# A change to a kernel

A Trainium2 kernel in Tile for eight cores. Each change is traced through the code before it is run; then its result is given, and at the end why.

## The inputs

From the reference program:

~~~python
kernel_name = 'mk_conv_seq_d1_conv_nhwc512_08b3f2'
_drawn_inputs = setup_float32
def setup_float32(seed: int = 0):
    np.random.seed(seed)
    _w = jnp.asarray
    def _rec_inputs():
        import jax
        import jax.numpy as jnp
        _gk = jax.random.key(0)
        x = 7.22e-05 + 1 * jax.random.normal(jax.random.fold_in(_gk, 1), (16, 32, 32, 512), jnp.float32)
        return x
    x = _rec_inputs()
    def _L0_conv_setup():
        import jax, jax.numpy as jnp
        import numpy as np
        CH = 512
        HEADS = 8
        HEAD_CH = 64
        HIDDEN = HEADS * HEAD_CH
        GROUPS = 32
        EPS = 1e-05
        def group_norm(x, scale, offset):
            b, h, w, c = x.shape
            xg = x.reshape(b, h, w, GROUPS, c // GROUPS)
            mean = jnp.mean(xg, axis=(1, 2, 4), keepdims=True)
            var = jnp.var(xg, axis=(1, 2, 4), keepdims=True)
            xg = (xg - mean) * jax.lax.rsqrt(var + EPS)
            return xg.reshape(b, h, w, c) * scale + offset
        key = jax.random.key(0)
        ks = jax.random.split(key, 6)
        x = jax.random.normal(ks[0], (16, 32, 32, CH), dtype=jnp.float32)
        gn_scale = jnp.ones((CH,), dtype=jnp.float32)
        gn_offset = jnp.zeros((CH,), dtype=jnp.float32)
        w_qkv = jax.random.normal(ks[1], (CH, 3 * HIDDEN), dtype=jnp.float32) * 0.02
        w_out = jax.random.normal(ks[2], (HIDDEN, CH), dtype=jnp.float32) * 0.02
        b_out = jax.random.normal(ks[3], (CH,), dtype=jnp.float32) * 0.02
        return {'x': x, 'gn_scale': gn_scale, 'gn_offset': gn_offset, 'w_qkv': w_qkv, 'w_out': w_out, 'b_out': b_out}
    _L0_conv_all = _L0_conv_setup()
    _L0_conv_in = {k: v for k, v in _L0_conv_all.items() if k in ('gn_scale', 'gn_offset', 'w_qkv', 'w_out', 'b_out', )}
    del _L0_conv_all
    return {
        "x": x,
        "L0_conv_gn_scale": _L0_conv_in["gn_scale"],
        "L0_conv_gn_offset": _L0_conv_in["gn_offset"],
        "L0_conv_w_qkv": _L0_conv_in["w_qkv"],
        "L0_conv_w_out": _L0_conv_in["w_out"],
        "L0_conv_b_out": _L0_conv_in["b_out"],
    }
def setup_float32(seed=0):
    import zlib
    import numpy as np
    out = dict(_drawn_inputs(seed))
    spreads = {'L0_conv_gn_scale': (1.0, 0.6), 'L0_conv_gn_offset': (0.0, 0.742)}
    factors = {'L0_conv_b_out': 3.014}
    for name, (base, spread) in spreads.items():
        noise = np.random.default_rng([zlib.crc32(name.encode()), seed]).standard_normal(out[name].shape)
        drawn = base * np.exp(spread * noise) if base else spread * noise
        out[name] = jnp.asarray(drawn.astype(out[name].dtype))
    for name, factor in factors.items():
        out[name] = (out[name] * factor).astype(out[name].dtype)
    return out
def setup_inputs():
    return {k: jnp.asarray(v).astype(jnp.bfloat16) for k, v in setup_float32(0).items()}
~~~

## The kernel

This version passes the check below.

~~~python
import numpy as np
import ml_dtypes
import concourse.bass as bass
import concourse.tile as tile
import concourse.replica_groups as rg
from concourse import mybir
from concourse.libnrt import PhysicalAddress
BF = mybir.dt.bfloat16
F32 = mybir.dt.float32
AF = mybir.ActivationFunctionType
ALU = mybir.AluOpType
ENG = mybir.EngineType
EPS = 1e-5
def input_shard_spec():
    return {"x": (("core_a", "core_b", "hbm"), None, None, None)}
def kernel(tc, ins, outs):
    nc = tc.nc
    x = ins["x"].rearrange("b h w c -> (b h w) c")
    out = outs[0].rearrange("b h w c -> (b h w) c")
    wqkv = ins["L0_conv_w_qkv"]
    wout = ins["L0_conv_w_out"]
    ident_d = nc.inline_tensor(np.eye(128).astype(ml_dtypes.bfloat16), name="ident_d")
    grp = np.kron(np.eye(8), np.ones((16, 16))) / 16.0
    grp_d = nc.inline_tensor(grp.astype(np.float32), name="grp_d")
    sends = [(0, 4), (4, 8), (8, 12), (12, 13), (13, 14), (14, 15), (15, 16)]
    recv = [nc.dram_tensor(f"recv{i}", [8, (b - a) * 128, 512], BF) for i, (a, b) in enumerate(sends)]
    import contextlib
    with contextlib.ExitStack() as es:
        sp = es.enter_context(tc.sbuf_pool(name="sp", bufs=1))
        pp = es.enter_context(tc.sbuf_pool(name="pp", bufs=8))
        wk = es.enter_context(tc.sbuf_pool(name="wk", bufs=2))
        pS = es.enter_context(tc.psum_pool(name="pS", bufs=3))
        pA = es.enter_context(tc.psum_pool(name="pA", bufs=1))
        pM = es.enter_context(tc.psum_pool(name="pM", bufs=1))
        ident = sp.tile([128, 128], BF, name="ident")
        grpm = sp.tile([128, 128], F32, name="grpm")
        ones = sp.tile([128, 64], BF, name="ones")
        nhalf = sp.tile([128, 4], F32, name="nhalf")
        xn = [sp.tile([128, 8, 512], BF, name=f"xn{i}") for i in range(2)]
        xT = [sp.tile([128, 4, 1024], BF, name=f"xT{i}") for i in range(2)]
        w = sp.tile([128, 4, 1536], BF, name="w")
        wo = sp.tile([128, 4, 512], BF, name="wo")
        bb = sp.tile([128, 512], BF, name="bb")
        gsc = sp.tile([128, 2, 4], BF, name="gsc")
        QT = [[sp.tile([128, 1024], BF, name=f"QT{i}{p}") for p in range(4)] for i in range(2)]
        KT = [[sp.tile([128, 1024], BF, name=f"KT{i}{p}") for p in range(4)] for i in range(2)]
        V = [[sp.tile([128, 512], BF, name=f"V{i}{t}") for t in range(8)] for i in range(2)]
        aT = [[sp.tile([128, 1024], BF, name=f"aT{i}{p}") for p in range(4)] for i in range(2)]
        ot = [sp.tile([128, b - a, 512], BF, name=f"ot{i}") for i, (a, b) in enumerate(sends)]
        nc.sync.dma_start(out=ident[:], in_=ident_d[:])
        for q in range(4):
            nc.sync.dma_start(
                out=xn[0][:, 2 * q:2 * q + 2, :],
                in_=x[q * 256:(q + 1) * 256, :].rearrange("(t p) c -> p t c", p=128))
        nc.scalar.dma_start(out=grpm[:], in_=grp_d[:])
        with nc.allow_non_contiguous_dma("norm parameters"):
            nc.scalar.dma_start(out=gsc[:, 0, :], in_=ins["L0_conv_gn_scale"].rearrange("(k p) -> p k", p=128))
            nc.scalar.dma_start(out=gsc[:, 1, :], in_=ins["L0_conv_gn_offset"].rearrange("(k p) -> p k", p=128))
        wv = wqkv.rearrange("(k p) d -> p k d", p=128)
        nc.scalar.dma_start(out=w[:], in_=wv)
        for q in range(2):
            nc.sync.dma_start(
                out=xn[1][:, 4 * q:4 * q + 4, :],
                in_=x[1024 + q * 512:1024 + (q + 1) * 512, :].rearrange("(t p) c -> p t c", p=128))
        nc.sync.dma_start(out=wo[:], in_=wout.rearrange("(k p) d -> p k d", p=128))
        nc.sync.dma_start(out=bb[:], in_=ins["L0_conv_b_out"][:].partition_broadcast(128))
        nc.vector.memset(ones[:], 1.0)
        nc.vector.memset(nhalf[:], -0.5)
        def mm_full(o, l, r, first, last):
            nc.tensor.matmul(o, l, r, start=first, stop=last)
        def mm_col(o, l, r, first, last):
            nc.tensor.matmul(o[0:64], l[:, 0:64], r, start=first, stop=last)
            nc.tensor.matmul(o[64:128], l[:, 64:128], r, start=first, stop=last)
        def copy(eng, o, i):
            if eng == "a":
                nc.scalar.copy(o, i)
            else:
                nc.vector.tensor_copy(o, i)
        def norm_image(im):
            halves = []
            st = sp.tile([128, 4, 2, 6], F32, name=f"st{im}")
            mv = sp.tile([128, 4, 2], F32, name=f"mv{im}")
            for h in range(2):
                s = pS.tile([128, 4, 512], BF, tag="S", name=f"xps{im}{h}")
                for t in range(4):
                    for k in range(4):
                        nc.tensor.transpose(s[:, k, t * 128:(t + 1) * 128],
                                            xn[im][:, 4 * h + t, k * 128:(k + 1) * 128], ident[:])
                for k in range(4):
                    nc.vector.bn_stats(st[:, k, h, :], s[:, k, :])
                halves.append(s)
            for k in range(4):
                nc.vector.bn_aggr(mv[:, k, :], st[:, k, :, :])
            tmp = sp.tile([128, 4], F32, name=f"tmp{im}")
            ab = sp.tile([128, 2, 4], F32, name=f"ab{im}")
            gs = sp.tile([128, 4, 2], F32, name=f"gs{im}")
            nc.vector.tensor_mul(tmp[:], mv[:, :, 0], mv[:, :, 0])
            nc.vector.tensor_add(mv[:, :, 1], mv[:, :, 1], tmp[:])
            g = pM.tile([128, 8], F32, tag="mm", name=f"g{im}")
            nc.tensor.matmul(g[:], grpm[:], mv[:].rearrange("p k s -> p (k s)"), start=True, stop=True)
            nc.vector.tensor_copy(gs[:], g[:].rearrange("p (k s) -> p k s", s=2))
            nc.vector.tensor_mul(tmp[:], gs[:, :, 0], gs[:, :, 0])
            nc.vector.scalar_tensor_tensor(tmp[:], gs[:, :, 1], EPS, tmp[:], ALU.add, ALU.subtract)
            rs = sp.tile([128, 4], F32, name=f"rs{im}")
            nc.gpsimd.tensor_tensor(rs[:], tmp[:], nhalf[:], ALU.pow)
            nc.vector.tensor_mul(ab[:, 0, :], rs[:], gsc[:, 0, :])
            nc.vector.tensor_mul(tmp[:], gs[:, :, 0], ab[:, 0, :])
            nc.vector.tensor_sub(ab[:, 1, :], gsc[:, 1, :], tmp[:])
            for h in range(2):
                for k in range(4):
                    nc.scalar.activation(xT[im][:, k, h * 512:(h + 1) * 512], halves[h][:, k, :], AF.Silu,
                                         bias=ab[:, 1, k:k + 1], scale=ab[:, 0, k:k + 1])
            for t in range(8):
                nc.gpsimd.tensor_add(xn[im][:, t, :], xn[im][:, t, :], bb[:])
        def qk_task(im, which, p, h, ps, mm, eng):
            dst = (QT if which == 0 else KT)[im][p]
            c = which * 512 + p * 128
            for k in range(4):
                mm(ps, w[:, k, c:c + 128], xT[im][:, k, h * 512:(h + 1) * 512], k == 0, k == 3)
            copy(eng, dst[:, h * 512:(h + 1) * 512], ps)
        def v_task(im, t, ps, mm, eng):
            for k in range(4):
                mm(ps, xT[im][:, k, t * 128:(t + 1) * 128], w[:, k, 1024:1536], k == 0, k == 3)
            copy(eng, V[im][t][:], ps)
        def o_task(im, t, ps, mm):
            for p in range(4):
                mm(ps, aT[im][p][:, t * 128:(t + 1) * 128], wo[:, p, :], p == 0, p == 3)
            g = im * 8 + t
            i = [a <= g < b for a, b in sends].index(True)
            nc.vector.tensor_add(ot[i][:, g - sends[i][0], :], ps, xn[im][:, t, :])
        def mtile():
            return pM.tile([128, 512], F32, tag="mm", name="mmt")[:]
        units = [(0, p, h) for p in range(4) for h in range(2)] + [(1, p, h) for h in range(2) for p in range(4)]
        chunks = [(u, j) for u in range(16) for j in range(8)]
        groups = [chunks[i:i + 2] for i in range(0, 128, 2)]
        Pt = {}
        av = {}
        acc = {}
        avs = {}
        def emit_qk(g):
            for (u, j) in groups[g]:
                im, p, h = units[u]
                s = pS.tile([128, 2, 512], F32, tag="S", name="s")
                for e in range(2):
                    nc.tensor.matmul(s[:, e, :], KT[im][p][64 * e:64 * e + 64, j * 128:(j + 1) * 128],
                                     QT[im][p][64 * e:64 * e + 64, h * 512:(h + 1) * 512], start=True, stop=True)
                pt = pp.tile([128, 2, 512], BF, tag="P", name="pt")
                nc.scalar.activation(pt[:], s[:], AF.Exp, scale=0.125)
                Pt[(u, j)] = pt
        def emit_av(g):
            for (u, j) in groups[g]:
                im, p, h = units[u]
                if j == 0:
                    av[u] = pA.tile([128, 512], F32, tag="av", name="avt")
                pt = Pt[(u, j)]
                for e in range(2):
                    hd = 2 * p + e
                    nc.tensor.matmul(av[u][64 * e:64 * e + 64, :], V[im][j][:, hd * 64:hd * 64 + 64], pt[:, e, :],
                                     start=(j == 0), stop=(j == 7))
                pool_js = (3, 5, 7) if im == 0 else ()
                eng, key = (nc.gpsimd, (u, 1)) if j in pool_js else (nc.vector, (u, 0))
                if key not in acc:
                    acc[key] = [pt, None]
                elif acc[key][1] is None:
                    a = wk.tile([128, 2, 512], BF, tag=f"acc{key[1]}", name="acc")
                    eng.tensor_add(a[:], acc[key][0][:], pt[:])
                    acc[key][1] = a
                else:
                    a = acc[key][1]
                    eng.tensor_add(a[:], a[:], pt[:])
                if j == 7:
                    avs[u] = wk.tile([128, 512], F32, tag="avs", name="avs")
                    nc.vector.tensor_copy(avs[u][:], av[u][:])
        def emit_norm(u):
            im, p, h = units[u]
            ps = mtile()
            accs = [acc[k][1] for k in ((u, 0), (u, 1)) if k in acc]
            for i, a in enumerate(accs):
                for e in range(2):
                    nc.tensor.matmul(ps[64 * e:64 * e + 64], ones[:], a[:, e, :], start=(i == 0),
                                     stop=(i == len(accs) - 1))
            ln = wk.tile([128, 512], F32, tag="ln", name="ln")
            r = wk.tile([128, 512], F32, tag="r", name="r")
            nc.scalar.activation(ln[:], ps, AF.Ln)
            nc.scalar.activation(r[:], ln[:], AF.Exp, scale=-1.0)
            nc.vector.tensor_mul(aT[im][p][:, h * 512:(h + 1) * 512], avs[u][:], r[:])
        with tc.manual_schedule(engines={ENG.PE, ENG.Activation}):
            norm_image(0)
            n = [0]
            def stile():
                s = pS.tile([128, 2, 512], F32, tag="S", name="sq")
                return [s[:, 0, :], s[:, 1, :]]
            def first(p):
                for which in (1, 0):
                    s = stile()
                    for h in range(2):
                        qk_task(0, which, p, h, s[h], mm_full, "a" if h else "v")
            first(0)
            norm_image(1)
            for t in range(0, 8, 2):
                s = stile()
                v_task(0, t, s[0], mm_full, "v")
                v_task(0, t + 1, s[1], mm_full, "a" if t < 4 else "v")
            nc.scalar.preload_act_table_set("natural_log_exp_and_others")
            emit_qk(0)
            tasks = []
            for p in range(1, 4):
                for which in (1, 0):
                    for h in range(2):
                        tasks.append((p * 8 - 1, 0, lambda p=p, which=which, h=h: qk_task(0, which, p, h, mtile(), mm_col, "v")))
            for t in range(8):
                tasks.append((32, 0, lambda t=t: v_task(1, t, mtile(), mm_col, "v")))
            for p in range(4):
                for h in range(2):
                    tasks.append((32 + p * 4 - 1, 0, lambda p=p, h=h: qk_task(1, 1, p, h, mtile(), mm_col, "v")))
                    tasks.append((32 + p * 4 + h * 16 - 1, 0, lambda p=p, h=h: qk_task(1, 0, p, h, mtile(), mm_col, "v")))
            for t in range(8):
                tasks.append((44 + t, 34, lambda t=t: o_task(0, t, mtile(), mm_col)))
            for t in range(4):
                tasks.append((58 + t, 50, lambda t=t: o_task(1, t, mtile(), mm_col)))
            tasks.sort(key=lambda e: e[0])
            total = len(tasks)
            done = 0
            for g in range(64):
                if g >= 1 and groups[g - 1][-1][1] == 7:
                    emit_norm(groups[g - 1][-1][0])
                if g + 1 < 64:
                    emit_qk(g + 1)
                emit_av(g)
                while tasks and (tasks[0][0] <= g + 1 or done < (g + 1) * total / 62) and tasks[0][1] <= g:
                    tasks.pop(0)[2]()
                    done += 1
            assert not tasks
            emit_norm(15)
            for t in range(4, 8):
                if t % 2 == 0:
                    s = stile()
                o_task(1, t, s[t % 2], mm_full)
        with tc.collective(replica_groups=[list(range(8))], shared_outs=[r[:] for r in recv], sems=len(sends)) as cc:
            for arm in tc.SwitchCoreId([ENG.Pool], n=256):
                rank = arm.logical % 8
                home = None
                for c in range(8):
                    q = PhysicalAddress(arm.pa.node_id, arm.pa.rid, c)
                    if q.to_logical() % 8 == 0:
                        home = q
                if rank:
                    mask = rg.get_dma_mask_from_physical(arm.pa.phys, home.phys)
                    for i in range(len(sends)):
                        cc.remote_dma(recv[i][rank].rearrange("(t p) c -> p t c", p=128), ot[i][:],
                                      remote_sem=cc.sems[i], pid=home.pnc, routing_id=home.rid, dma_engine_mask=mask)
                else:
                    cc.wait_entry_barrier(synchronizes=[recv[0][:]])
                    tot = 0
                    for c in range(8):
                        q = PhysicalAddress(arm.pa.node_id, arm.pa.rid, c)
                        if q.phys != home.phys:
                            tot += bin(rg.get_dma_mask_from_physical(q.phys, home.phys)).count("1")
                    for i in range(len(sends)):
                        cc.wait_inc(cc.sems[i], tot, acquire=[recv[i][:]])
        ov = out.rearrange("(r q) c -> r q c", r=8)
        pid = nc.sync.partition_id()
        with tc.If(pid == 0):
            for i, (a, b) in enumerate(sends):
                nc.sync.dma_start(out=ov[0][a * 128:b * 128, :].rearrange("(t p) c -> p t c", p=128), in_=ot[i][:])
                if b - a > 1:
                    nc.sync.dma_start(out=ov[1:5, a * 128:b * 128, :], in_=recv[i][1:5])
                    nc.sync.dma_start(out=ov[5:8, a * 128:b * 128, :], in_=recv[i][5:8])
                else:
                    nc.sync.dma_start(out=ov[1:8, a * 128:b * 128, :], in_=recv[i][1:8])
~~~

## The check

Each version is built for the chip and then run in the instruction-level simulator with its race detector on. The run must end, and the outputs must be finite and agree with the reference within bounds. A version can fail by a data race, a semaphore race, a deadlock, NaN or inf, wrong values, a read of memory that it has not written, or a refusal by the build. The simulator fills memory that was never written with NaN and refuses most reads of bytes that still belong to an earlier tile. Tile gives a tile its slot at its first write; tiles of one tag take their slots in the order in which the code first writes them, while other ready work may be reordered; a deadlock over slots is found when the kernel is built. The race detector takes semaphore waits and drains, with what follows from them, as order. Queue order serves between TensorE's matmuls and transposes, except in the row-tile case below; on another engine it does not order a compute instruction's write after an earlier compute instruction's read, whatever the distance. It also counts as data races, when nothing orders them, two engines on one PSUM bank and 32-partition quadrant, reads included; two matmuls from different row tiles of one tiling mode into one bank and quadrant; and two Pool instructions in which different Q7 cores both read or both write the same 16 partitions, the cores being counted from each operand's start partition. A wait on an engine's compute instruction covers its earlier compute instructions. Most reads of SBUF or PSUM bytes last written under another tensor's name are refused, padding included.

## Change 1, to the kernel above

~~~diff
--- before.py
+++ after.py
@@ -1,3 +1,4 @@
+import contextlib
 import numpy as np
 import ml_dtypes
 import concourse.bass as bass
@@ -22,19 +23,17 @@
     ident_d = nc.inline_tensor(np.eye(128).astype(ml_dtypes.bfloat16), name="ident_d")
     grp = np.kron(np.eye(8), np.ones((16, 16))) / 16.0
     grp_d = nc.inline_tensor(grp.astype(np.float32), name="grp_d")
-    sends = [(0, 4), (4, 8), (8, 12), (12, 13), (13, 14), (14, 15), (15, 16)]
-    recv = [nc.dram_tensor(f"recv{i}", [8, (b - a) * 128, 512], BF) for i, (a, b) in enumerate(sends)]
-    import contextlib
+    sends = [(0, 2), (2, 4), (4, 6), (6, 8), (8, 10), (10, 12), (12, 14), (14, 15), (15, 16)]
+    n_sb = 2
+    recv = [nc.dram_tensor(f"recv{i}", [8, (b - a) * 128, 512], BF) for i, (a, b) in enumerate(sends[:-n_sb])]
     with contextlib.ExitStack() as es:
         sp = es.enter_context(tc.sbuf_pool(name="sp", bufs=1))
         pp = es.enter_context(tc.sbuf_pool(name="pp", bufs=8))
         wk = es.enter_context(tc.sbuf_pool(name="wk", bufs=2))
-        pS = es.enter_context(tc.psum_pool(name="pS", bufs=3))
-        pA = es.enter_context(tc.psum_pool(name="pA", bufs=1))
-        pM = es.enter_context(tc.psum_pool(name="pM", bufs=1))
         ident = sp.tile([128, 128], BF, name="ident")
         grpm = sp.tile([128, 128], F32, name="grpm")
         ones = sp.tile([128, 64], BF, name="ones")
+        warm = sp.tile([128, 512], BF, name="warm")
         nhalf = sp.tile([128, 4], F32, name="nhalf")
         xn = [sp.tile([128, 8, 512], BF, name=f"xn{i}") for i in range(2)]
         xT = [sp.tile([128, 4, 1024], BF, name=f"xT{i}") for i in range(2)]
@@ -47,118 +46,125 @@
         V = [[sp.tile([128, 512], BF, name=f"V{i}{t}") for t in range(8)] for i in range(2)]
         aT = [[sp.tile([128, 1024], BF, name=f"aT{i}{p}") for p in range(4)] for i in range(2)]
         ot = [sp.tile([128, b - a, 512], BF, name=f"ot{i}") for i, (a, b) in enumerate(sends)]
+        recv += [sp.tile([128, 8, 512], BF, name=f"rsb{i}") for i in range(n_sb)]
         nc.sync.dma_start(out=ident[:], in_=ident_d[:])
-        for q in range(4):
-            nc.sync.dma_start(
-                out=xn[0][:, 2 * q:2 * q + 2, :],
-                in_=x[q * 256:(q + 1) * 256, :].rearrange("(t p) c -> p t c", p=128))
-        nc.scalar.dma_start(out=grpm[:], in_=grp_d[:])
+        for im in range(2):
+            for q in range(2):
+                nc.sync.dma_start(
+                    out=xn[im][:, 4 * q:4 * q + 4, :],
+                    in_=x[im * 1024 + q * 512:im * 1024 + (q + 1) * 512, :].rearrange("(t p) c -> p t c", p=128))
         with nc.allow_non_contiguous_dma("norm parameters"):
             nc.scalar.dma_start(out=gsc[:, 0, :], in_=ins["L0_conv_gn_scale"].rearrange("(k p) -> p k", p=128))
             nc.scalar.dma_start(out=gsc[:, 1, :], in_=ins["L0_conv_gn_offset"].rearrange("(k p) -> p k", p=128))
+        nc.scalar.dma_start(out=grpm[:], in_=grp_d[:])
         wv = wqkv.rearrange("(k p) d -> p k d", p=128)
-        nc.scalar.dma_start(out=w[:], in_=wv)
-        for q in range(2):
-            nc.sync.dma_start(
-                out=xn[1][:, 4 * q:4 * q + 4, :],
-                in_=x[1024 + q * 512:1024 + (q + 1) * 512, :].rearrange("(t p) c -> p t c", p=128))
+        nc.sync.dma_start(out=w[:], in_=wv)
         nc.sync.dma_start(out=wo[:], in_=wout.rearrange("(k p) d -> p k d", p=128))
         nc.sync.dma_start(out=bb[:], in_=ins["L0_conv_b_out"][:].partition_broadcast(128))
         nc.vector.memset(ones[:], 1.0)
         nc.vector.memset(nhalf[:], -0.5)
+        nc.gpsimd.memset(warm[:], 0.0)
         def mm_full(o, l, r, first, last):
             nc.tensor.matmul(o, l, r, start=first, stop=last)
         def mm_col(o, l, r, first, last):
             nc.tensor.matmul(o[0:64], l[:, 0:64], r, start=first, stop=last)
             nc.tensor.matmul(o[64:128], l[:, 64:128], r, start=first, stop=last)
-        def copy(eng, o, i):
-            if eng == "a":
-                nc.scalar.copy(o, i)
-            else:
-                nc.vector.tensor_copy(o, i)
-        def norm_image(im):
-            halves = []
-            st = sp.tile([128, 4, 2, 6], F32, name=f"st{im}")
+        pB = tc.psum_pool(name="pB", bufs=8)
+        pb = pB.__enter__()
+        xps = {}
+        nst = [sp.tile([128, 4, 2, 6], F32, name=f"st{im}") for im in range(2)]
+        nab = [sp.tile([128, 2, 4], F32, name=f"ab{im}") for im in range(2)]
+        def norm_transpose(im, h, kp):
+            s = pb.tile([128, 2, 512], BF, tag="B", name=f"xps{im}{h}{kp}")
+            xps[(im, h, kp)] = s
+            for t in range(4):
+                for k in range(2):
+                    nc.tensor.transpose(s[:, k, t * 128:(t + 1) * 128],
+                                        xn[im][:, 4 * h + t, (2 * kp + k) * 128:(2 * kp + k + 1) * 128], ident[:])
+            for k in range(2):
+                nc.vector.bn_stats(nst[im][:, 2 * kp + k, h, :], s[:, k, :])
+        def norm_stats(im):
+            st, ab = nst[im], nab[im]
             mv = sp.tile([128, 4, 2], F32, name=f"mv{im}")
-            for h in range(2):
-                s = pS.tile([128, 4, 512], BF, tag="S", name=f"xps{im}{h}")
-                for t in range(4):
-                    for k in range(4):
-                        nc.tensor.transpose(s[:, k, t * 128:(t + 1) * 128],
-                                            xn[im][:, 4 * h + t, k * 128:(k + 1) * 128], ident[:])
-                for k in range(4):
-                    nc.vector.bn_stats(st[:, k, h, :], s[:, k, :])
-                halves.append(s)
+            tmp = sp.tile([128, 4], F32, name=f"tmp{im}")
+            gs = sp.tile([128, 4, 2], F32, name=f"gs{im}")
+            rs = sp.tile([128, 4], F32, name=f"rs{im}")
             for k in range(4):
                 nc.vector.bn_aggr(mv[:, k, :], st[:, k, :, :])
-            tmp = sp.tile([128, 4], F32, name=f"tmp{im}")
-            ab = sp.tile([128, 2, 4], F32, name=f"ab{im}")
-            gs = sp.tile([128, 4, 2], F32, name=f"gs{im}")
             nc.vector.tensor_mul(tmp[:], mv[:, :, 0], mv[:, :, 0])
             nc.vector.tensor_add(mv[:, :, 1], mv[:, :, 1], tmp[:])
-            g = pM.tile([128, 8], F32, tag="mm", name=f"g{im}")
+            g = pb.tile([128, 8], F32, tag="B", name=f"g{im}")
             nc.tensor.matmul(g[:], grpm[:], mv[:].rearrange("p k s -> p (k s)"), start=True, stop=True)
             nc.vector.tensor_copy(gs[:], g[:].rearrange("p (k s) -> p k s", s=2))
             nc.vector.tensor_mul(tmp[:], gs[:, :, 0], gs[:, :, 0])
             nc.vector.scalar_tensor_tensor(tmp[:], gs[:, :, 1], EPS, tmp[:], ALU.add, ALU.subtract)
-            rs = sp.tile([128, 4], F32, name=f"rs{im}")
             nc.gpsimd.tensor_tensor(rs[:], tmp[:], nhalf[:], ALU.pow)
             nc.vector.tensor_mul(ab[:, 0, :], rs[:], gsc[:, 0, :])
             nc.vector.tensor_mul(tmp[:], gs[:, :, 0], ab[:, 0, :])
             nc.vector.tensor_sub(ab[:, 1, :], gsc[:, 1, :], tmp[:])
-            for h in range(2):
-                for k in range(4):
-                    nc.scalar.activation(xT[im][:, k, h * 512:(h + 1) * 512], halves[h][:, k, :], AF.Silu,
-                                         bias=ab[:, 1, k:k + 1], scale=ab[:, 0, k:k + 1])
-            for t in range(8):
-                nc.gpsimd.tensor_add(xn[im][:, t, :], xn[im][:, t, :], bb[:])
-        def qk_task(im, which, p, h, ps, mm, eng):
-            dst = (QT if which == 0 else KT)[im][p]
+        def norm_silu(im, h):
+            ab = nab[im]
+            for k in range(4):
+                nc.scalar.activation(xT[im][:, k, h * 512:(h + 1) * 512], xps[(im, h, k // 2)][:, k % 2, :], AF.Silu,
+                                     bias=ab[:, 1, k:k + 1], scale=ab[:, 0, k:k + 1])
+        def qk_task(im, which, p, h):
+            dst = (QT if which == 0 else KT)[im][p][:, h * 512:(h + 1) * 512]
             c = which * 512 + p * 128
-            for k in range(4):
-                mm(ps, w[:, k, c:c + 128], xT[im][:, k, h * 512:(h + 1) * 512], k == 0, k == 3)
-            copy(eng, dst[:, h * 512:(h + 1) * 512], ps)
-        def v_task(im, t, ps, mm, eng):
-            for k in range(4):
-                mm(ps, xT[im][:, k, t * 128:(t + 1) * 128], w[:, k, 1024:1536], k == 0, k == 3)
-            copy(eng, V[im][t][:], ps)
-        def o_task(im, t, ps, mm):
-            for p in range(4):
-                mm(ps, aT[im][p][:, t * 128:(t + 1) * 128], wo[:, p, :], p == 0, p == 3)
+            return ([lambda ps, mm, k=k: mm(ps, w[:, k, c:c + 128], xT[im][:, k, h * 512:(h + 1) * 512], k == 0, k == 3)
+                     for k in range(4)], lambda ps: nc.vector.tensor_copy(dst, ps))
+        def v_task(im, t):
+            return ([lambda ps, mm, k=k: mm(ps, xT[im][:, k, t * 128:(t + 1) * 128], w[:, k, 1024:1536], k == 0, k == 3)
+                     for k in range(4)], lambda ps: nc.vector.tensor_copy(V[im][t][:], ps))
+        def o_task(im, t):
             g = im * 8 + t
             i = [a <= g < b for a, b in sends].index(True)
-            nc.vector.tensor_add(ot[i][:, g - sends[i][0], :], ps, xn[im][:, t, :])
-        def mtile():
-            return pM.tile([128, 512], F32, tag="mm", name="mmt")[:]
-        units = [(0, p, h) for p in range(4) for h in range(2)] + [(1, p, h) for h in range(2) for p in range(4)]
-        chunks = [(u, j) for u in range(16) for j in range(8)]
-        groups = [chunks[i:i + 2] for i in range(0, 128, 2)]
-        Pt = {}
-        av = {}
-        acc = {}
-        avs = {}
+            return ([lambda ps, mm, p=p: mm(ps, aT[im][p][:, t * 128:(t + 1) * 128], wo[:, p, :], p == 0, p == 3)
+                     for p in range(4)],
+                    lambda ps: nc.vector.tensor_add(ot[i][:, g - sends[i][0], :], ps, xn[im][:, t, :]))
+        def run(task, ps, mm):
+            for f in task[0]:
+                f(ps, mm)
+            task[1](ps)
+        blocks = [[(0, 512), (512, 512)], [(0, 512), (512, 256), (768, 256)]]
+        units = [(0, p, i0, L) for p in range(4) for (i0, L) in blocks[0]]
+        units += [(1, p, i0, L) for (i0, L) in blocks[1] for p in range(4)]
+        chunks = [(u, c) for u in range(len(units)) for c in range(units[u][3] // 64)]
+        groups = [chunks[i:i + 2] for i in range(0, len(chunks), 2)]
+        NG = len(groups)
+        end_group = {}
+        for g, grp_ in enumerate(groups):
+            for (u, c) in grp_:
+                end_group[u] = g
+        Pt, av, acc, avs = {}, {}, {}, {}
         def emit_qk(g):
-            for (u, j) in groups[g]:
-                im, p, h = units[u]
+            for (u, c) in groups[g]:
+                im, p, i0, L = units[u]
+                n = 512 // L
                 s = pS.tile([128, 2, 512], F32, tag="S", name="s")
-                for e in range(2):
-                    nc.tensor.matmul(s[:, e, :], KT[im][p][64 * e:64 * e + 64, j * 128:(j + 1) * 128],
-                                     QT[im][p][64 * e:64 * e + 64, h * 512:(h + 1) * 512], start=True, stop=True)
+                for jj in range(n):
+                    j = c * n + jj
+                    for e in range(2):
+                        nc.tensor.matmul(s[:, e, jj * L:(jj + 1) * L],
+                                         KT[im][p][64 * e:64 * e + 64, j * 128:(j + 1) * 128],
+                                         QT[im][p][64 * e:64 * e + 64, i0:i0 + L], start=True, stop=True)
                 pt = pp.tile([128, 2, 512], BF, tag="P", name="pt")
                 nc.scalar.activation(pt[:], s[:], AF.Exp, scale=0.125)
-                Pt[(u, j)] = pt
+                Pt[(u, c)] = pt
         def emit_av(g):
-            for (u, j) in groups[g]:
-                im, p, h = units[u]
-                if j == 0:
-                    av[u] = pA.tile([128, 512], F32, tag="av", name="avt")
-                pt = Pt[(u, j)]
-                for e in range(2):
-                    hd = 2 * p + e
-                    nc.tensor.matmul(av[u][64 * e:64 * e + 64, :], V[im][j][:, hd * 64:hd * 64 + 64], pt[:, e, :],
-                                     start=(j == 0), stop=(j == 7))
-                pool_js = (3, 5, 7) if im == 0 else ()
-                eng, key = (nc.gpsimd, (u, 1)) if j in pool_js else (nc.vector, (u, 0))
+            for (u, c) in groups[g]:
+                im, p, i0, L = units[u]
+                n = 512 // L
+                if c == 0:
+                    av[u] = pA.tile([128, 512], F32, tag="av", name="avt")[:, 0:L]
+                pt = Pt[(u, c)]
+                for jj in range(n):
+                    j = c * n + jj
+                    for e in range(2):
+                        hd = 2 * p + e
+                        nc.tensor.matmul(av[u][64 * e:64 * e + 64, :], V[im][j][:, hd * 64:hd * 64 + 64],
+                                         pt[:, e, jj * L:(jj + 1) * L], start=(j == 0), stop=(j == 7))
+                pool_cs = (3, 5, 7) if im == 0 else ()
+                eng, key = (nc.gpsimd, (u, 1)) if c in pool_cs else (nc.vector, (u, 0))
                 if key not in acc:
                     acc[key] = [pt, None]
                 elif acc[key][1] is None:
@@ -168,103 +174,138 @@
                 else:
                     a = acc[key][1]
                     eng.tensor_add(a[:], a[:], pt[:])
-                if j == 7:
-                    avs[u] = wk.tile([128, 512], F32, tag="avs", name="avs")
-                    nc.vector.tensor_copy(avs[u][:], av[u][:])
+                if c == 8 // n - 1:
+                    avs[u] = wk.tile([128, 512], F32, tag="avs", name="avs")[:, 0:L]
+                    nc.vector.tensor_copy(avs[u], av[u])
         def emit_norm(u):
-            im, p, h = units[u]
-            ps = mtile()
-            accs = [acc[k][1] for k in ((u, 0), (u, 1)) if k in acc]
-            for i, a in enumerate(accs):
+            im, p, i0, L = units[u]
+            n = 512 // L
+            ps = mtile()[:, 0:L]
+            parts = [(acc[k][1], jj) for k in ((u, 0), (u, 1)) if k in acc for jj in range(n)]
+            for i, (a, jj) in enumerate(parts):
                 for e in range(2):
-                    nc.tensor.matmul(ps[64 * e:64 * e + 64], ones[:], a[:, e, :], start=(i == 0),
-                                     stop=(i == len(accs) - 1))
-            ln = wk.tile([128, 512], F32, tag="ln", name="ln")
-            r = wk.tile([128, 512], F32, tag="r", name="r")
-            nc.scalar.activation(ln[:], ps, AF.Ln)
-            nc.scalar.activation(r[:], ln[:], AF.Exp, scale=-1.0)
-            nc.vector.tensor_mul(aT[im][p][:, h * 512:(h + 1) * 512], avs[u][:], r[:])
-        with tc.manual_schedule(engines={ENG.PE, ENG.Activation}):
-            norm_image(0)
-            n = [0]
-            def stile():
-                s = pS.tile([128, 2, 512], F32, tag="S", name="sq")
-                return [s[:, 0, :], s[:, 1, :]]
-            def first(p):
-                for which in (1, 0):
-                    s = stile()
-                    for h in range(2):
-                        qk_task(0, which, p, h, s[h], mm_full, "a" if h else "v")
-            first(0)
-            norm_image(1)
-            for t in range(0, 8, 2):
-                s = stile()
-                v_task(0, t, s[0], mm_full, "v")
-                v_task(0, t + 1, s[1], mm_full, "a" if t < 4 else "v")
+                    nc.tensor.matmul(ps[64 * e:64 * e + 64], ones[:], a[:, e, jj * L:(jj + 1) * L], start=(i == 0),
+                                     stop=(i == len(parts) - 1))
+            ln = wk.tile([128, 512], F32, tag="ln", name="ln")[:, 0:L]
+            r = wk.tile([128, 512], F32, tag="r", name="r")[:, 0:L]
+            nc.scalar.activation(ln, ps, AF.Ln)
+            nc.scalar.activation(r, ln, AF.Exp, scale=-1.0)
+            nc.vector.tensor_mul(aT[im][p][:, i0:i0 + L], avs[u], r)
+        with tc.manual_schedule(engines={ENG.PE, ENG.Activation, ENG.DVE}):
+            for h in range(2):
+                for kp in range(2):
+                    norm_transpose(0, h, kp)
+            norm_stats(0)
+            norm_transpose(1, 0, 0)
+            norm_transpose(1, 0, 1)
+            norm_transpose(1, 1, 0)
+            norm_silu(0, 0)
+            norm_silu(0, 1)
+            norm_transpose(1, 1, 1)
+            def btile():
+                return pb.tile([128, 512], F32, tag="B", name="bt")[:]
+            run(qk_task(0, 1, 0, 0), btile(), mm_full)
+            run(qk_task(0, 0, 0, 0), btile(), mm_full)
+            norm_stats(1)
+            for t in range(2):
+                run(v_task(0, t), btile(), mm_full)
+            norm_silu(1, 0)
+            norm_silu(1, 1)
             nc.scalar.preload_act_table_set("natural_log_exp_and_others")
+            run(qk_task(0, 1, 0, 1), btile(), mm_full)
+            run(qk_task(0, 0, 0, 1), btile(), mm_full)
+            for t in range(2, 8):
+                run(v_task(0, t), btile(), mm_full)
+            pB.__exit__(None, None, None)
+            pS = es.enter_context(tc.psum_pool(name="pS", bufs=3, reuse_waits="tile"))
+            pA = es.enter_context(tc.psum_pool(name="pA", bufs=1, reuse_waits="tile"))
+            pM = es.enter_context(tc.psum_pool(name="pM", bufs=1, reuse_waits="tile"))
+            def mtile():
+                return pM.tile([128, 512], F32, tag="mm", name="mmt")[:]
             emit_qk(0)
+            for im in range(2):
+                for t in range(8):
+                    nc.gpsimd.tensor_add(xn[im][:, t, :], xn[im][:, t, :], bb[:])
+            def start_of(u):
+                return min(g for g, c in enumerate(groups) if any(v == u for v, _ in c))
             tasks = []
             for p in range(1, 4):
                 for which in (1, 0):
                     for h in range(2):
-                        tasks.append((p * 8 - 1, 0, lambda p=p, which=which, h=h: qk_task(0, which, p, h, mtile(), mm_col, "v")))
+                        tasks.append((start_of(2 * p) - 2, 0, qk_task(0, which, p, h)))
             for t in range(8):
-                tasks.append((32, 0, lambda t=t: v_task(1, t, mtile(), mm_col, "v")))
+                tasks.append((start_of(8) - 2, 0, v_task(1, t)))
             for p in range(4):
                 for h in range(2):
-                    tasks.append((32 + p * 4 - 1, 0, lambda p=p, h=h: qk_task(1, 1, p, h, mtile(), mm_col, "v")))
-                    tasks.append((32 + p * 4 + h * 16 - 1, 0, lambda p=p, h=h: qk_task(1, 0, p, h, mtile(), mm_col, "v")))
+                    tasks.append((start_of(8 + p) - 2, 0, qk_task(1, 1, p, h)))
+                    tasks.append((start_of(8 + p + 4 * h) - 2, 0, qk_task(1, 0, p, h)))
             for t in range(8):
-                tasks.append((44 + t, 34, lambda t=t: o_task(0, t, mtile(), mm_col)))
+                tasks.append((end_group[7] + 6 + t, end_group[7] + 2, o_task(0, t)))
             for t in range(4):
-                tasks.append((58 + t, 50, lambda t=t: o_task(1, t, mtile(), mm_col)))
+                tasks.append((end_group[11] + 6 + t, end_group[11] + 2, o_task(1, t)))
+            for t in range(4, 6):
+                tasks.append((end_group[15] + 6 + t, end_group[15] + 2, o_task(1, t)))
             tasks.sort(key=lambda e: e[0])
-            total = len(tasks)
-            done = 0
-            for g in range(64):
-                if g >= 1 and groups[g - 1][-1][1] == 7:
-                    emit_norm(groups[g - 1][-1][0])
-                if g + 1 < 64:
+            flat = []
+            for d, e, t in tasks:
+                for i in range(4):
+                    flat.append((d, e, t, i))
+            total, done, cur = len(flat), 0, None
+            for g in range(NG):
+                if g >= 1:
+                    for (u, c) in groups[g - 1]:
+                        if end_group[u] == g - 1 and c == units[u][3] // 64 - 1:
+                            emit_norm(u)
+                if g + 1 < NG:
                     emit_qk(g + 1)
                 emit_av(g)
-                while tasks and (tasks[0][0] <= g + 1 or done < (g + 1) * total / 62) and tasks[0][1] <= g:
-                    tasks.pop(0)[2]()
+                ends = g in end_group.values()
+                while done < total and flat[done][1] <= g and (
+                        flat[done][0] <= g or done < (g + 1) * total / (NG - 1) or (ends and done % 4)):
+                    d, e, t, i = flat[done]
+                    if i == 0:
+                        cur = mtile()
+                    t[0][i](cur, mm_col)
+                    if i == 3:
+                        t[1](cur)
                     done += 1
-            assert not tasks
-            emit_norm(15)
-            for t in range(4, 8):
-                if t % 2 == 0:
-                    s = stile()
-                o_task(1, t, s[t % 2], mm_full)
-        with tc.collective(replica_groups=[list(range(8))], shared_outs=[r[:] for r in recv], sems=len(sends)) as cc:
+            assert done == total, (done, total)
+            last = [o_task(1, t) for t in (6, 7)]
+            s = pS.tile([128, 2, 512], F32, tag="S", name="so")
+            for i in range(3):
+                for q in range(2):
+                    last[q][0][i](s[:, q, :], mm_col)
+            emit_norm(len(units) - 1)
+            for q in range(2):
+                last[q][0][3](s[:, q, :], mm_col)
+                last[q][1](s[:, q, :])
+        ND = len(sends)
+        with tc.collective(replica_groups=[list(range(8))], shared_outs=[r[:] for r in recv], sems=ND) as cc:
             for arm in tc.SwitchCoreId([ENG.Pool], n=256):
                 rank = arm.logical % 8
-                home = None
-                for c in range(8):
-                    q = PhysicalAddress(arm.pa.node_id, arm.pa.rid, c)
-                    if q.to_logical() % 8 == 0:
-                        home = q
+                chip = [PhysicalAddress(arm.pa.node_id, arm.pa.rid, c) for c in range(8)]
+                (home,) = [q for q in chip if q.to_logical() % 8 == 0]
                 if rank:
                     mask = rg.get_dma_mask_from_physical(arm.pa.phys, home.phys)
-                    for i in range(len(sends)):
-                        cc.remote_dma(recv[i][rank].rearrange("(t p) c -> p t c", p=128), ot[i][:],
-                                      remote_sem=cc.sems[i], pid=home.pnc, routing_id=home.rid, dma_engine_mask=mask)
+                    for i in range(ND):
+                        if i < ND - n_sb:
+                            o, src = recv[i][rank].rearrange("(t p) c -> p t c", p=128), ot[i][:]
+                        else:
+                            o, src = recv[i][:, rank, :], ot[i][:, 0, :]
+                        cc.remote_dma(o, src, remote_sem=cc.sems[i], pid=home.pnc, routing_id=home.rid,
+                                      dma_engine_mask=mask)
                 else:
                     cc.wait_entry_barrier(synchronizes=[recv[0][:]])
-                    tot = 0
-                    for c in range(8):
-                        q = PhysicalAddress(arm.pa.node_id, arm.pa.rid, c)
-                        if q.phys != home.phys:
-                            tot += bin(rg.get_dma_mask_from_physical(q.phys, home.phys)).count("1")
-                    for i in range(len(sends)):
+                    tot = sum(bin(rg.get_dma_mask_from_physical(q.phys, home.phys)).count("1")
+                              for q in chip if q.phys != home.phys)
+                    for i in range(ND):
                         cc.wait_inc(cc.sems[i], tot, acquire=[recv[i][:]])
         ov = out.rearrange("(r q) c -> r q c", r=8)
         pid = nc.sync.partition_id()
         with tc.If(pid == 0):
             for i, (a, b) in enumerate(sends):
                 nc.sync.dma_start(out=ov[0][a * 128:b * 128, :].rearrange("(t p) c -> p t c", p=128), in_=ot[i][:])
-                if b - a > 1:
-                    nc.sync.dma_start(out=ov[1:5, a * 128:b * 128, :], in_=recv[i][1:5])
-                    nc.sync.dma_start(out=ov[5:8, a * 128:b * 128, :], in_=recv[i][5:8])
+                if i < ND - n_sb:
+                    nc.sync.dma_start(out=ov[1:8, a * 128:b * 128, :], in_=recv[i][1:8])
                 else:
-                    nc.sync.dma_start(out=ov[1:8, a * 128:b * 128, :], in_=recv[i][1:8])
+                    nc.sync.dma_start(out=ov[1:8, a * 128:b * 128, :].rearrange("r p c -> p r c"), in_=recv[i][:, 1:8, :])
~~~

### Trace

1. The hunks in order:
   - The `contextlib` import moves to the top.
   - `sends` goes from 7 to 9 entries, and the last `n_sb = 2` receive buffers become SBUF tiles `rsb0`, `rsb1` of [128, 8, 512] BF.
   - A `warm` tile is added.
   - Input DMAs are regrouped, with `w` on the sync queue.
   - The front uses one 8-bank PSUM pool `pB`; `pS`, `pA`, `pM` open later with `reuse_waits="tile"`.
   - The norm is split into transpose, stats and silu parts.
   - Tasks become four matmuls plus an evacuation, and are paced singly.
   - Image 1's second half is cut into two 256-wide query blocks.
   - `ENG.DVE` joins the manual schedule.
   - The `xn += bb` adds move later.
   - The tail interleaves with the last `emit_norm`.
   - The collective and the stores follow the new receive list.

2. Front PSUM slots. Every tag "B" tile takes at most 2 KiB: [128,2,512] BF is 2048 bytes, [128,512] F32 is 2048 bytes. First writes run: four xps of image 0, `g0`, three xps of image 1, which fills 8. The ninth is `xps111`. Can it get a slot? `g0` is released by the copy to `gs`, and image 0's tiles by `norm_silu(0, *)`, which precedes it in the code and needs only `norm_stats(0)`. Next, four xps of image 1 stay live while K, Q, `g1`, V0, V1 pass through the other four; K is released by a DVE copy that precedes `norm_stats(1)` in DVE order. Each release lies earlier in code than the write needing it, so PE, ACT and DVE in code order form no cycle.

3. Norm arithmetic. `xps[(im, h, k // 2)][:, k % 2, :]` matches the transposes of channel block `2 * kp + k`. `nst[:, 2*kp+k, h, :]` fills all of k 0..3, h 0..1 before `bn_aggr`. Silu writes xT columns h*512..; the first Q, K and V0..V1 read columns 0:512 only, written by `norm_silu(0,0)`. Values are as before.

4. Do the new pools conflict with `pB`? `pS` 3×2 banks + 1 + 1 = 8 banks, all `pB`'s. `pB.__exit__` runs before they open, and `reuse_waits="tile"` asks for waits against the old tiles. The last V copies come earlier on DVE than anything in the loop, so a wait can be met. How the builder records these waits is not printed; the lines show nothing that defeats them.

5. Units. Image 0 gives 8 units of 512; image 1 gives 4 of 512 and 8 of 256: 20 units, 96 + 32 = 128 chunks, `NG` = 64. Units 8..11 take groups 32..47, 12..15 take 48..55, 16..19 take 56..63, two groups each, so no group straddles units. For L=256, n=2, c runs 0..3 and j = 2c + jj covers 0..7.

6. Scores at L=256: four matmuls in one `s`. Row tile e always writes bank e, so different row tiles never share a bank. The jj=1 matmul has `start=True` in the bank jj=0 wrote. Does it destroy jj=0? The Trainium skill (PSUM — Partial Sum Buffer) says the first matmul clears bits over the bank and not data; jj=0's group is already complete, so its scores survive.

7. AV and denominators. `av[u]` accumulates j=0..7 over both jj. `parts` holds (acc, 0) and (acc, 1) for L=256, start at i=0 and stop at the last, so both key halves are summed. `acc0` has 2 slots: unit u's tile is read by `emit_norm(u)`, one group after its end, and unit u+2 first writes at least two groups after that. `avs`, `ln`, `r` are sliced to L and written over the whole slice before reading.

8. `pM` has one buffer, and a task may now stop halfway across a group boundary. Would `emit_norm`'s `mtile()` then wait on a half-written tile whose remaining matmuls come later on PE? That would be a cycle. The condition `(ends and done % 4)` continues a started task in any group that ends a unit, and `emit_norm` for that unit runs at the next group's start. The four pieces share one readiness value, so `flat[done][1] <= g` cannot stop them. Each `emit_norm` therefore meets a finished tile, evacuated already in DVE order.

9. Deadlines. K/Q of p=1: `start_of(2) - 2` = 6; `emit_qk(8)` is issued at g=7. V of image 1: 30, needed at 32. Q h=1 for p: 46 + 2p, needed by `emit_qk(48+2p)` at 47 + 2p. `o_task(0,t)` becomes ready at 33, after `emit_norm(7)` at 32; `o_task(1,0..3)` at 49 after norm 11 at 48; `o_task(1,4..5)` at 57 after norm 15 at 56. Does a ready bound block an earlier deadline behind it? o(0,0) is ready at 33 and the next Q/K deadline is 38, so no. 50 tasks give 200 pieces; at g=62 the pace is 63·200/63 = 200, so the assert holds.

10. Tail. Pieces 0..2 of o(1,6), o(1,7) read `aT[1][0..2]` columns 768:1024: units 16..18, whose last norm (18, ending group 61) is issued at g=62. Piece 3 follows `emit_norm(19)`. The two groups lie in separate banks, and `emit_norm` writes the `pM` bank, so no start flag clears a partial sum. `mm_col` halves occupy different quadrants.

11. Pool work. `xn += bb` comes after the transposes in code; Tile tracks that read before write, and the outputs read `xn` later still. All start at partition 0. `warm` is written and never read, harmless.

12. SBUF growth: 16 KiB for `rsb`, 1 KiB for `warm`. The sum is about 148 KiB in `sp`, 16 in `pp`, 20 in `wk`: 184 of about 208 KiB.

13. SBUF receive. Sender `rank` writes `recv[i][:, rank, :]`, [128, 512], from `ot[i][:, 0, :]`, same shape. Core 0 reads `[:, 1:8, :]`, written by ranks 1..7; row 0 is unread. `rsb` has its own tag in a one-buffer pool, so no earlier tile owns those bytes when an early remote write lands. Each DMA has its own semaphore, `tot` sums the same masks, and `acquire=[recv[i][:]]` precedes the store. The Trainium skill (Debugging Trainium Hangs) ties remote writes to a hang only beside crossbar transposes; the transposes here are on PE. Store shapes match: [128, 7, 512] on both sides.

14. Ranking: the riskiest new access is the `pM` tile across group boundaries, closed by `(ends and done % 4)`. What remains is builder acceptance of SBUF tiles in `shared_outs` and of the pool reuse, where no printed line shows a fault. The forecast is a pass.

Verdict before the run: it passes the check (chance of passing: 79 in 100).

### Result

The version passed the check.

## Why change 1 passed

A near version deadlocked:

~~~text
concourse.bass_interp.DeadlockException: Deadlock detected!
Tile mmt_541 (needed by I-542, InstMatmult from kernel.py::187) is waiting for a slot of tag 'mm' of pool 'pM' (bufs=1); all of that tag's slots are held by mmt_538.
If the tiles on a line above must be live at the same time, raise bufs= for their tag or give some of them another tag.
Core 0, ins I-543, InstMatmult from kernel.py::187 deadlocked waiting for instruction I-542, InstMatmult from kernel.py::187 to start in instruction I-543
Core 0, ins I-544, InstMatmult from kernel.py::187 deadlocked waiting for instruction I-543, InstMatmult from kernel.py::187 to start in instruction I-544
[cut]
~~~

From that version to this one:

~~~diff
--- before.py
+++ after.py
@@ -260,6 +260,7 @@
                     emit_qk(g + 1)
                 emit_av(g)
+                ends = g in end_group.values()
                 while done < total and flat[done][1] <= g and (
-                        flat[done][0] <= g or done < (g + 1) * total / (NG - 1)):
+                        flat[done][0] <= g or done < (g + 1) * total / (NG - 1) or (ends and done % 4)):
                     d, e, t, i = flat[done]
                     if i == 0:
~~~

The easiest place to break was `pM`, which has `bufs=1` on tag `mm` while PE runs in written order under `tc.manual_schedule`. A paced task takes `mtile()` at piece 0 and frees it only after `t[1](cur)` at piece 3, and `emit_norm` takes a tile of the same tag.

At g=3 no deadline is due (the earliest is 6) and the pace limit is 4·200/63, about 12.7. Without the added line the loop stops at `done` = 13, one piece into the fourth task. At g=4 `emit_norm(0)` then needs a second `mm` tile, while the three pieces that would free the first stand behind it on PE.

The near version's message says this: `mmt_541` waits for a slot of `pM` (bufs=1) held by `mmt_538`, and later matmuls wait behind I-542. Counted from the hunk headers of the two diffs, line 187 is the matmul of `emit_norm`, so `mmt_541` is its tile.

`(ends and done % 4)` carries `done` to 16 at g=3. Every norm follows a group in `end_group.values()`, and the four pieces share one readiness value, so each norm finds the tile written and its evacuation issued. The deciding rule, a slot freed only by work queued behind its waiter, comes from the code and the message.

On a chip. No chip run of this version is shown, and a pass in the simulator leaves that open.

The trace in hindsight. The forecast was right. Step 8 decided it: it named the cycle that the near version's message shows and the line that closes it. Two wordings are false.
- Step 1, "Tasks become four matmuls": a paced task has four pieces, but `mm_col` issues two matmuls in each, so eight.
- Step 13, "Each DMA has its own semaphore": there are nine semaphores for 7·9 = 63 remote DMAs. Seven senders share each one, and `tot` sums all seven masks.

The other counts recompute: 20 units, 128 chunks, 64 groups, 50 tasks, 200 pieces, about 184 KiB. Step 4 and the doubt in step 14 rested on builder behaviour that is not printed. The pass settles that the build takes `reuse_waits="tile"` and SBUF tiles in `shared_outs`.

To carry over. When a task holding a one-buffer PSUM tile is split into pieces paced across loop trips on a manually ordered engine, check by count that it is finished wherever other code takes a tile of that tag.
